# A change to a kernel

A Trainium2 kernel in Tile for eight cores. Each change is traced through the code before it is run; then its result is given, and at the end why.

## The inputs

From the reference program:

~~~python
kernel_name = 'mk_flamingo_gated_d1_seqx_r4_2bcc33'
~~~

The reference program's inputs, by name, type and shape, before any split over the cores:

~~~text
x: bfloat16 [8, 256, 512]
ctx_2048: bfloat16 [8, 256, 512]
mask_Bx1x2048_fk1: bfloat16 [8, 1, 512]
g_xattn: bfloat16 [1]
g_ffn: bfloat16 [1]
L0_xattn_Wq: bfloat16 [256, 256]
L0_xattn_bq: bfloat16 [256]
L0_xattn_Wk: bfloat16 [256, 256]
L0_xattn_bk: bfloat16 [256]
L0_xattn_Wv: bfloat16 [256, 256]
L0_xattn_bv: bfloat16 [256]
L0_ffn_Wr: bfloat16 [32, 512]
L0_ffn_U: bfloat16 [32, 512, 16]
L0_ffn_V: bfloat16 [32, 16, 512]
L0_ffn_attr: bfloat16 [32, 32]
L0_ffn_Wa: bfloat16 [1, 32]
~~~

## The kernel

This version passes the check below.

~~~python
from concourse import bass, mybir
from concourse.libnrt import PhysicalAddress
from concourse.masks import make_identity
from concourse.replica_groups import get_dma_mask_from_physical
import concourse.tile as tile
F32 = mybir.dt.float32
BF16 = mybir.dt.bfloat16
ALU = mybir.AluOpType
ACTF = mybir.ActivationFunctionType
ET = mybir.EngineType
AX = mybir.AxisListType
R8 = ("core_a", "core_b", "hbm")
T = 512
EPS = 1e-5
LIM_K, LIM_Q = 450.0, 200.0
def input_shard_spec():
    return {
        "x": (R8, None, None),
        "ctx_2048": (R8, None, None),
        "mask_Bx1x2048_fk1": (R8, None, None),
    }
def logical_to_phys(logical, node):
    for k in range(128):
        pa = PhysicalAddress.from_phys(k, node_id=node)
        if pa.to_logical() == logical:
            return pa
    raise AssertionError(logical)
def kernel(tc: tile.TileContext, ins: dict, outs: list) -> None:
    nc = tc.nc
    x_d, c_d, m_d = ins["x"], ins["ctx_2048"], ins["mask_Bx1x2048_fk1"]
    out = outs[0]
    V, G, S, P = nc.vector, nc.gpsimd, nc.scalar, nc.tensor
    FG = [(0, 128), (128, 64), (192, 64)]
    with (
        tc.sbuf_pool(name="const", bufs=1) as cp,
        tc.sbuf_pool(name="work", bufs=2) as wp,
        tc.sbuf_pool(name="epool", bufs=6) as ep,
        tc.psum_pool(name="ps_s", bufs=3) as ps_s,
        tc.psum_pool(name="ps_acc", bufs=1) as ps_acc,
        tc.psum_pool(name="ps_w", bufs=1) as ps_w,
    ):
        x_sb = cp.tile([128, 2, T], BF16, name="x_sb")
        ctx_sb = cp.tile([128, 2, T], BF16, name="ctx_sb")
        w_sb = cp.tile([128, 3, 2, 256], BF16, name="w_sb")
        nc.sync.dma_start(out=x_sb[:, 0], in_=x_d[0, 0:128, :])
        S.dma_start(out=x_sb[:, 1], in_=x_d[0, 128:256, :])
        nc.sync.dma_start(out=w_sb[:, 0], in_=ins["L0_xattn_Wk"].rearrange("(a p) c -> p a c", p=128))
        S.dma_start(out=w_sb[:, 1], in_=ins["L0_xattn_Wq"].rearrange("(a p) c -> p a c", p=128))
        nc.sync.dma_start(out=ctx_sb[:], in_=c_d[0].rearrange("(a p) t -> p a t", p=128))
        S.preload_act_table_set("natural_log_exp_and_others")
        nc.sync.dma_start(out=w_sb[:, 2], in_=ins["L0_xattn_Wv"].rearrange("(a p) c -> p a c", p=128))
        ident = cp.tile([128, 128], BF16, name="ident")
        ones = cp.tile([128, 128], BF16, name="ones")
        bpad = cp.tile([1, 2, 16, 32], BF16, name="bpad")
        wT = cp.tile([128, 2, 2, 16, 32], BF16, name="wT")
        V.memset(bpad[:], 0.0)
        V.memset(ones[:], 1.0)
        V.memset(bpad[:, 0, :, 16:17], 1.0)
        V.memset(bpad[:, 1, :, 17:18], 999424.0)
        V.memset(wT[:], 0.0)
        eps_t = cp.tile([128, 1], F32, name="eps_t")
        V.memset(eps_t[:], EPS)
        ones_t = cp.tile([128, 128], BF16, name="ones_t")
        V.memset(ones_t[:], 1.0 / T)
        bones = cp.tile([128, 4], BF16, name="bones")
        lim = cp.tile([128, 2], F32, name="lim")
        V.memset(lim[:, 0:1], LIM_K)
        V.memset(lim[:, 1:2], LIM_Q)
        mhalf = cp.tile([128, 1], F32, name="mhalf")
        V.memset(mhalf[:], -0.5)
        bvb = cp.tile([128, 256], BF16, name="bvb")
        msk = cp.tile([128, 4], BF16, name="msk")
        gg = cp.tile([128, 2], BF16, name="gg")
        for bi, nm in enumerate(("L0_xattn_bk", "L0_xattn_bq")):
            G.dma_start(out=bpad[:, bi, :, 0:16], in_=ins[nm].rearrange("(o h d) -> o h d", o=1, d=16))
        G.affine_select(ident[:], ones[:], [[-1, 128]], ALU.is_equal, 0.0, base=0, channel_multiplier=1)
        G.dma_start(out=msk[:], in_=m_d[0, 0].rearrange("(p c) -> p c", c=4))
        G.dma_start(out=bvb[:], in_=ins["L0_xattn_bv"].rearrange("(o c) -> o c", o=1).broadcast_to([128, 256]))
        G.dma_start(out=gg[:, 0:1], in_=ins["g_xattn"].rearrange("(o c) -> o c", o=1).broadcast_to([128, 1]))
        G.dma_start(out=gg[:, 1:2], in_=ins["g_ffn"].rearrange("(o c) -> o c", o=1).broadcast_to([128, 1]))
        wr_sb = cp.tile([32, T], BF16, name="wr_sb")
        nc.sync.dma_start(out=wr_sb[:], in_=ins["L0_ffn_Wr"][:, :])
        attr_sb = cp.tile([32, 32], BF16, name="attr_sb")
        nc.sync.dma_start(out=attr_sb[:], in_=ins["L0_ffn_attr"][:, :])
        wa_sb = cp.tile([32, 1], BF16, name="wa_sb")
        nc.sync.dma_start(out=wa_sb[:], in_=ins["L0_ffn_Wa"].rearrange("o a -> a o"))
        xg = []
        for g, (lo, n) in enumerate(FG[0:1]):
            xt = cp.tile([n, T], BF16, name=f"xg{g}")
            nc.sync.dma_start(out=xt[:], in_=x_d[0, lo : lo + n, :])
            xg.append(xt)
        u_sb = cp.tile([128, 32, 64], BF16, name="u_sb")
        nc.sync.dma_start(out=u_sb[:], in_=ins["L0_ffn_U"].rearrange("s (p c) r -> p s (c r)", c=4))
        v_sb = cp.tile([128, 4, T], BF16, name="v_sb")
        for qq in range(4):
            nc.sync.dma_start(
                out=v_sb[32 * qq : 32 * qq + 32],
                in_=ins["L0_ffn_V"].rearrange("s (m q) h -> q s m h", q=4)[qq],
            )
        st = cp.tile([128, 2, V.BN_STATS_DIM], F32, name="st")
        mv = cp.tile([128, 2, 2], F32, name="mv")
        xn = cp.tile([128, 2, T], BF16, name="xn")
        rstd = cp.tile([128, 2], F32, name="rstd")
        wvT = cp.tile([128, 2, 256], BF16, name="wvT")
        bias = cp.tile([128, 8], F32, name="bias")
        kT = cp.tile([128, 4, T], BF16, name="kT")
        qT = cp.tile([128, 4, T], BF16, name="qT")
        vaug = cp.tile([128, 4, 16, 17], BF16, name="vaug")
        def w_half(wi, o, pool, tag, eng):
            pt = pool.tile([128, 2, 128], BF16, name="pt", tag=tag)
            for a in range(2):
                P.transpose(pt[:, a], w_sb[:, wi, o, a * 128 : (a + 1) * 128], ident[:])
            eng(wT[:, wi, :, 8 * o : 8 * o + 8, 0:16], pt[:].rearrange("p a (h d) -> p a h d", d=16))
        def project(i, which, pool, tag, act=False):
            src = ctx_sb if which == 0 else xn
            dst = kT if which == 0 else qT
            pp = pool.tile([128, T], F32, name="pp", tag=tag)
            for a in range(2):
                P.matmul(
                    pp[:],
                    wT[:, which, a].rearrange("p h d -> p (h d)")[:, i * 128 : (i + 1) * 128],
                    src[:, a],
                    start=a == 0,
                    stop=a == 1,
                )
            kq[i, which] = pp
            if act is not None:
                evac_kq(i, which, act)
        kq = {}
        sqk = {}
        okc, okn = {}, {}
        def square(i, which, eng):
            t = cp.tile([128, T], BF16, name=f"sqk{which}{i}")
            src = (kT if which == 0 else qT)[:, i]
            eng.tensor_tensor(t[:], src, src, ALU.mult)
            sqk[i, which] = t
        def check_norms(i0):
            ch = ps_w.tile([128, 2, 2, 4, 4], F32, name="ch", tag="w")
            for w in range(2):
                for i in range(2):
                    for c in range(4):
                        P.matmul(
                            ch[:, w, i, c], sqk[i0 + i, w][:, c * 128 : (c + 1) * 128], bones[:], start=True, stop=True
                        )
            mx = cp.tile([128, 2], F32, name=f"mx{i0}")
            V.tensor_reduce(mx[:], ch[:].rearrange("p w i c j -> p w (i c j)"), AX.X, ALU.max)
            okc[i0] = cp.tile([128, 2], BF16, name=f"okc{i0}")
            V.tensor_tensor(okc[i0][:], mx[:], lim[:], ALU.is_le)
        def count_ok(i0):
            cn = ps_w.tile([1, 1], F32, name="cn", tag="w")
            for w in range(2):
                P.matmul(cn[:], okc[i0][:, w : w + 1], ones[:, 0:1], start=w == 0, stop=w == 1)
            okn[i0] = cp.tile([1, 1], mybir.dt.int32, name=f"okn{i0}")
            V.tensor_copy(okn[i0][:], cn[:])
        def evac_kq(i, which, act):
            pp = kq.pop((i, which))
            dst = kT if which == 0 else qT
            o = dst[:, i].rearrange("k (c p) -> k c p", c=4)
            r = pp[:].rearrange("k (p c) -> k c p", c=4)
            b = bias[:, 4 * which + i : 4 * which + i + 1]
            if act == "split":
                S.activation(o[:, 0:2], r[:, 0:2], ACTF.Identity, bias=b)
                V.tensor_scalar(o[:, 2:4], r[:, 2:4], b, None, ALU.add)
            elif act:
                S.activation(o, r, ACTF.Identity, bias=b)
            else:
                V.tensor_scalar(o, r, b, None, ALU.add)
        def v_weights(pool, tag):
            pt = pool.tile([128, 2, 256], BF16, name="ptv", tag=tag)
            for a in range(2):
                for o in range(2):
                    P.transpose(pt[:, a, o * 128 : (o + 1) * 128], w_sb[:, 2, o, a * 128 : (a + 1) * 128], ident[:])
            V.tensor_copy(wvT[:], pt[:])
        bvm = cp.tile([128, 4, 256], BF16, name="bvm")
        def project_v():
            pp = ps_s.tile([128, 4, 256], F32, name="ppv", tag="sp")
            for c in range(4):
                for a in range(2):
                    P.matmul(
                        pp[:, c],
                        ctx_sb[:, a].rearrange("k (p c) -> k c p", c=4)[:, c],
                        wvT[:, a],
                        start=a == 0,
                        stop=a == 1,
                    )
            return pp
        def evac_v(pp):
            for c in range(4):
                V.scalar_tensor_tensor(
                    vaug[:, c, :, 0:16],
                    pp[:, c].rearrange("p (h d) -> p h d", d=16),
                    msk[:, c : c + 1],
                    bvm[:, c].rearrange("p (h d) -> p h d", d=16),
                    ALU.mult,
                    ALU.add,
                )
        tg = cp.tile([128, 2], F32, name="tg")
        tmg = cp.tile([128, 4], F32, name="tmg")
        def gates():
            V.tensor_scalar(tg[:], tg[:], 1.0, None, ALU.add)
            V.reciprocal(tg[:], tg[:])
            V.tensor_scalar(tg[:], tg[:], -2.0, 1.0, ALU.mult, ALU.add)
            V.tensor_scalar(tmg[:], msk[:], tg[:, 0:1], None, ALU.mult)
        xc = cp.tile([128, 2, T], BF16, name="xc")
        xcT = cp.tile([128, 4, 256], BF16, name="xcT")
        wrT = cp.tile([128, 4, 32], BF16, name="wrT")
        aw = cp.tile([128, 32], F32, name="aw")
        def prep_x():
            pt = ps_w.tile([128, 2, 4, 128], BF16, name="ptx", tag="w")
            for a in range(2):
                for c in range(4):
                    P.transpose(pt[:, a, c], xc[:, a].rearrange("k (p c) -> k c p", c=4)[:, c], ident[:])
            for a in range(2):
                V.tensor_copy(xcT[:, :, a * 128 : (a + 1) * 128], pt[:, a])
        def prep_router():
            pt = ps_w.tile([128, 5, 32], BF16, name="ptr", tag="w")
            for c in range(4):
                P.transpose(pt[:, c], wr_sb[:].rearrange("k (p c) -> k c p", c=4)[:, c], ident[0:32, 0:32])
            P.transpose(pt[0:32, 4], attr_sb[:], ident[0:32, 0:32])
            V.tensor_copy(wrT[:], pt[:, 0:4])
            atT = cp.tile([32, 32], BF16, name="atT")
            V.tensor_copy(atT[:], pt[0:32, 4])
            war = cp.tile([32, 128], BF16, name="war")
            V.tensor_copy(war[:], wa_sb[:].broadcast_to([32, 128]))
            pz = ps_w.tile([128, 32], F32, name="pz", tag="w")
            P.matmul(pz[:], war[:], atT[:], start=True, stop=True)
            awl = cp.tile([128, 32], F32, name="awl")
            V.tensor_copy(awl[:], pz[:])
            S.activation(aw[:], awl[:], ACTF.Exp, scale=-1.0)
        def router_gate():
            V.tensor_scalar(aw[:], aw[:], 1.0, None, ALU.add)
            V.reciprocal(aw[:], aw[:])
        uc = cp.tile([128, 4, T], BF16, name="uc")
        def prep_u(c):
            V.tensor_copy(
                uc[:, c].rearrange("p (r s) -> p r s", r=16),
                u_sb[:, :, c * 16 : (c + 1) * 16].rearrange("p s r -> p r s"),
            )
        at_t = [cp.tile([128, 4, n], BF16, name=f"at{g}") for g, (lo, n) in enumerate(FG)]
        x2_t = [cp.tile([128, 4, n], BF16, name=f"x2_{g}") for g, (lo, n) in enumerate(FG)]
        xz_t = [cp.tile([128, 4, n], BF16, name=f"xz{g}") for g, (lo, n) in enumerate(FG)]
        sq_t = [cp.tile([128, 4, n], BF16, name=f"sq{g}") for g, (lo, n) in enumerate(FG)]
        GRP = [(0, 0), (0, 64), (1, 0), (2, 0)]
        lands = [cp.tile([n, 8, T], BF16, name=f"land{g}") for g, (lo, n) in enumerate(FG)]
        with tc.collective(
            replica_groups=[list(range(8))], shared_outs=[l[:] for l in lands], sems=3
        ) as cc:
            es = {}
            accs = {}
            def burst(n, hold=False, pre=0):
                i, c = divmod(n, 4)
                held = None
                for pair in range(2):
                    sp = ps_s.tile([128, 2, T], F32, name="sp", tag="sp")
                    if pair == 0:
                        for _ in range(pre):
                            P.matmul(sp[:, 0], ident[:], x_sb[:, 0], start=True, stop=True)
                    for jj in range(2):
                        j = pair * 2 + jj
                        P.matmul(
                            sp[:, jj],
                            kT[32 * j : 32 * j + 32, i, c * 128 : (c + 1) * 128],
                            qT[32 * j : 32 * j + 32, i, :],
                            start=True,
                            stop=True,
                        )
                    e = ep.tile([128, 2, T], BF16, name="e")
                    es[n, pair] = e
                    def act(e=e, sp=sp):
                        S.activation(e[:], sp[:], ACTF.Exp, scale=0.25)
                    if hold and pair == 1:
                        held = act
                    else:
                        act()
                return held
            def pv(n, pair, e=None, acc=None):
                i, c = divmod(n, 4)
                first = c == 0 and pair == 0
                if acc is None:
                    if first:
                        accs[i] = ps_acc.tile([128, T], F32, name="acc", tag="acc")
                    acc = accs[i]
                    e = es.pop((n, pair))
                av = acc[:, 0:272].rearrange("p (c h e) -> p c h e", c=4, h=4)
                for jj in range(2):
                    j = pair * 2 + jj
                    for tcn in range(4):
                        P.matmul(
                            av[:, tcn, j],
                            e[:, jj, tcn * 128 : (tcn + 1) * 128],
                            vaug[:, c, 4 * i + j],
                            start=first and jj == 0 and tcn == 0,
                            stop=pair == 1 and c == 3 and jj == 1 and tcn == 3,
                            skip_group_check=True,
                        )
            def normalise(i, last):
                g, off = GRP[i]
                av = accs[i][:, 0:272].rearrange("p (c h e) -> p c h e", c=4, h=4)
                at, x2 = (t[:, :, off : off + 64] for t in (at_t[g], x2_t[g]))
                r = wp.tile([128, 4, 4], F32, name="r")
                V.tensor_scalar(r[:], av[:, :, :, 16], 1e-36, None, ALU.max)
                V.reciprocal(r[:], r[:])
                V.tensor_tensor(r[:], r[:], tmg[:].unsqueeze(2).broadcast_to([128, 4, 4]), ALU.mult)
                V.tensor_tensor(
                    at.rearrange("p c (h d) -> p c h d", d=16),
                    av[:, :, :, 0:16],
                    r[:].unsqueeze(3).broadcast_to([128, 4, 4, 16]),
                    ALU.mult,
                )
                E = V if i >= 2 else G
                E.tensor_tensor(x2, at, xcT[:, :, 64 * i : 64 * i + 64], ALU.add)
            def exact_max(i0, acc):
                mrow = cp.tile([1, 2, T], BF16, name=f"mrow{i0}")
                for i in range(2):
                    nc.sync.dma_start(
                        out=mrow[:, i].rearrange("o (c p) -> o c p", c=4),
                        in_=m_d[0].rearrange("o (p c) -> o c p", c=4),
                    )
                V.tensor_scalar(mrow[:], mrow[:], 1.0, None, ALU.subtract)
                for j in range(4):
                    nc.sync.dma_start(out=kT[32 * j + 17 : 32 * j + 18, i0 : i0 + 2], in_=mrow[:])
                nm = cp.tile([128, 4, 8], BF16, name=f"nm{i0}")
                mxr = cp.tile([128, 1], F32, name=f"mxr{i0}")
                for h in range(8):
                    i, j = i0 + h // 4, h % 4
                    for c in range(4):
                        sp = ps_w.tile([128, T], F32, name="spm", tag="w")
                        P.matmul(
                            sp[:],
                            qT[32 * j : 32 * j + 32, i, c * 128 : (c + 1) * 128],
                            kT[32 * j : 32 * j + 32, i, :],
                            start=True,
                            stop=True,
                        )
                        V.tensor_reduce(mxr[:], sp[:], AX.X, ALU.max)
                        V.tensor_scalar(nm[:, c, h : h + 1], mxr[:], -1.0, None, ALU.mult)
                nt = ps_w.tile([8, 4, 128], BF16, name="nt", tag="w")
                for c in range(4):
                    P.transpose(nt[:, c], nm[:, c], ident[:])
                nms = cp.tile([8, T], BF16, name=f"nms{i0}")
                V.tensor_copy(nms[:], nt[:].rearrange("h c p -> h (c p)"))
                for h in range(8):
                    i, j = i0 + h // 4, h % 4
                    nc.sync.dma_start(out=qT[32 * j + 16 : 32 * j + 17, i], in_=nms[h : h + 1, :])
                for n in range(4 * i0, max(es)[0] + 1):
                    i, c = divmod(n, 4)
                    for pair in range(2):
                        pending = (n, pair) in es
                        e = es[n, pair] if pending else ep.tile([128, 2, T], BF16, name="e")
                        for jj in range(2):
                            j = pair * 2 + jj
                            sp = ps_w.tile([128, T], F32, name="spr", tag="w")
                            P.matmul(
                                sp[:],
                                kT[32 * j : 32 * j + 32, i, c * 128 : (c + 1) * 128],
                                qT[32 * j : 32 * j + 32, i, :],
                                start=True,
                                stop=True,
                            )
                            S.activation(e[:, jj], sp[:], ACTF.Exp, scale=0.25)
                        if not pending:
                            pv(n, pair, e=e, acc=acc)
            def guard(i0):
                engines = [ET.PE, ET.DVE, ET.Activation, ET.SP]
                ok = nc.values_load(okn[i0][:], engines=engines, min_val=0, max_val=256)
                with tc.If(ok < 256, preferred_fallthrough_block=False):
                    exact_max(i0, accs[i0])
            def ffn(g):
                lo, n = FG[g]
                last = g == 2
                at, x2, xz, sq = at_t[g], x2_t[g], xz_t[g], sq_t[g]
                def bank(shape, nm):
                    if last:
                        return ps_s.tile(shape, F32, name=nm, tag="sp")
                    return ps_w.tile(shape, F32, name=nm, tag="w")
                def attn_back(dst, start):
                    for c in range(4):
                        P.matmul(
                            dst.rearrange("k (p c) -> k c p", c=4)[:, c], at[:, c], ident[:], start=start and c == 0,
                            stop=not start and c == 3, skip_group_check=True,
                        )
                if last:
                    stt = bank([128, T], "stt")[:]
                    hub = bank([128, T], "hub")[:]
                else:
                    stt = hub = bank([128, T], "stt")[:]
                mean, sc, ss = stt[:, 0:n], stt[0:n, 128:160], stt[0:n, 160:161]
                if n == 64:
                    hu = hub[:, 192:448].rearrange("k (m t) -> k m t", m=4)
                for c in range(4):
                    P.matmul(mean, ones_t[:], at[:, c], start=c == 0, stop=c == 3)
                V.tensor_tensor(xz[:], x2[:], mean.unsqueeze(1).broadcast_to([128, 4, n]), ALU.subtract)
                V.tensor_tensor(sq[:], xz[:], xz[:], ALU.mult)
                if not last:
                    yield
                for c in range(4):
                    P.matmul(sc, xz[:, c], wrT[:, c], start=c == 0, stop=c == 3)
                for c in range(4):
                    P.matmul(ss, sq[:, c], ones_t[:, 0:1], start=c == 0, stop=c == 3)
                if n == 128:
                    scs = wp.tile([n, 33], F32, name=f"scs{g}")
                    V.tensor_copy(scs[:], stt[0:n, 128:161])
                    sc, ss = scs[:, 0:32], scs[:, 32:33]
                def hidden(hu, ms=range(4)):
                    for m in ms:
                        for c in range(4):
                            P.matmul(
                                hu[:, m],
                                uc[:, c, m * 128 : (m + 1) * 128],
                                xz[:, c],
                                start=c == 0,
                                stop=c == 3,
                            )
                if last:
                    hidden(hu)
                rs = wp.tile([n, 1], F32, name=f"rs{g}")
                if last:
                    S.activation(rs[:], ss, ACTF.Ln, bias=eps_t[0:n])
                    S.activation(rs[:], rs[:], ACTF.Exp, scale=-0.5)
                else:
                    var = wp.tile([n, 1], F32, name=f"var{g}")
                    V.tensor_scalar(var[:], ss, EPS, None, ALU.add)
                    G.tensor_tensor(rs[:], var[:], mhalf[0:n], ALU.pow)
                m8 = wp.tile([n, 8], F32, name=f"m8{g}")
                V.max(m8[:], sc)
                d = wp.tile([n, 32], F32, name=f"d{g}")
                V.tensor_scalar(d[:], sc, m8[:, 0:1], None, ALU.subtract)
                if not last:
                    yield
                p = wp.tile([n, 32], F32, name=f"p{g}")
                z = wp.tile([n, 1], F32, name=f"z{g}")
                S.activation(p[:], d[:], ACTF.Exp, scale=rs[:], accum_out=z[:])
                hus = wp.tile([128, 4, n], BF16, name=f"hus{g}")
                if g == 1:
                    yield
                if not last:
                    if n == 128:
                        hu = bank([128, 4, n], "hu")[:]
                    hidden(hu)
                V.tensor_copy(hus[:], hu)
                if last:
                    gx = hub[:, 448 : 448 + n]
                    xa = ps_acc.tile([n, T], F32, name="xa", tag="acc")[:]
                    P.matmul(xa, ident[:, 64:128], x_sb[:, 1], start=True, stop=False, skip_group_check=True)
                    attn_back(xa, False)
                    xs = wp.tile([n, T], F32, name=f"xs{g}")
                    S.copy(xs[:], xa)
                elif g == 0:
                    yield
                mp = wp.tile([n, 4, 32], BF16, name=f"mp{g}")
                s2 = wp.tile([n, 1], F32, name=f"s2{g}")
                ga = wp.tile([n, 1], F32, name=f"ga{g}")
                junk = wp.tile([n, 32], F32, name=f"junk{g}")
                hg = wp.tile([128, 4, n], BF16, name=f"hg{g}")
                V.scalar_tensor_tensor(
                    mp[:],
                    sc.unsqueeze(1).broadcast_to([n, 4, 32]),
                    m8[:, 1:2],
                    p[:].unsqueeze(1).broadcast_to([n, 4, 32]),
                    ALU.is_ge,
                    ALU.mult,
                    accum_out=s2[:],
                )
                def expand(src):
                    P.matmul(gx, src[:].rearrange("k q s -> k (q s)"), ident[0:n, 0:n], start=True, stop=True)
                    V.tensor_tensor(hg[:], gx.unsqueeze(1).broadcast_to([128, 4, n]), hus[:], ALU.mult)
                if last:
                    expand(mp)
                V.scalar_tensor_tensor(junk[:], mp[:, 0], 4.0, aw[0:n], ALU.mult, ALU.mult, accum_out=ga[:])
                rr = wp.tile([n, 1], F32, name=f"rr{g}")
                co = wp.tile([n, 1], F32, name=f"co{g}")
                rt = wp.tile([n, 1], F32, name=f"rt{g}")
                V.scalar_tensor_tensor(rr[:], z[:], 4e-8, s2[:], ALU.mult, ALU.add)
                V.tensor_tensor(rt[:], rs[:], tg[0:n, 1:2], ALU.mult)
                V.reciprocal(rr[:], rr[:])
                V.tensor_tensor(rt[:], rt[:], rr[:], ALU.mult)
                V.scalar_tensor_tensor(co[:], ga[:], 0.8, rr[:], ALU.mult, ALU.mult)
                V.scalar_tensor_tensor(co[:], co[:], 3.6, rt[:], ALU.add, ALU.mult)
                if not last:
                    mpc = wp.tile([n, 4, 32], BF16, name=f"mpc{g}")
                    V.tensor_scalar(mpc[:], mp[:], co[:], None, ALU.mult)
                    yield
                    gx = bank([128, n], "gx")[:]
                    expand(mpc)
                    yield
                y = bank([n, T], "y")
                yo = wp.tile([n, T], BF16, name=f"yo{g}")
                if g == 1:
                    P.matmul(y[:], ident[:, 0:64], x_sb[:, 1], start=True, stop=False, skip_group_check=True)
                    attn_back(y[:], False)
                    yield
                elif g == 0:
                    attn_back(y[:], True)
                for m in range(4):
                    P.matmul(y[:], hg[:, m], v_sb[:, m], start=last and m == 0, stop=m == 3, skip_group_check=True)
                if last:
                    V.scalar_tensor_tensor(yo[:], y[:], co[:], xs[:], ALU.mult, ALU.add)
                elif g == 1:
                    S.copy(yo[:], y[:])
                else:
                    V.tensor_tensor(yo[:], y[:], xg[g][:], ALU.add)
                send(g, yo)
            def send(g, yo):
                lo, n = FG[g]
                sem = cc.sems[g]
                for arm in tc.SwitchCoreId([ET.Pool, ET.SP], n=128):
                    base = arm.logical - arm.logical % 8
                    rank = arm.logical % 8
                    pas = [logical_to_phys(base + r, arm.node_id_4) for r in range(8)]
                    masks = [get_dma_mask_from_physical(pa.phys, pas[0].phys) for pa in pas]
                    if rank:
                        cc.remote_dma(
                            lands[g][:, rank],
                            yo[:],
                            remote_sem=sem,
                            pid=pas[0].pnc,
                            routing_id=pas[0].rid,
                            dma_engine_mask=masks[rank],
                        )
                    else:
                        if g == 0:
                            cc.wait_entry_barrier(synchronizes=[l[:] for l in lands])
                        nc.sync.dma_start(out=out[0, lo : lo + n, :], in_=yo[:])
                        cc.wait_inc(sem, sum(bin(m).count("1") for m in masks[1:]), acquire=[lands[g][:]])
                        nc.sync.dma_start(
                            out=out[1:8, lo : lo + n, :].rearrange("b t h -> t b h"), in_=lands[g][:, 1:8]
                        )
            with tc.manual_schedule(engines={ET.PE, ET.DVE, ET.Activation}):
                warm = ps_w.tile([128, T], F32, name="warm", tag="w")
                def warm_up(k):
                    for _ in range(k):
                        P.matmul(warm[:, 0:128], ones[:], ones[:], start=True, stop=True)
                warm_up(26)
                V.bn_stats(st[:, 0], x_sb[:, 0])
                V.bn_stats(st[:, 1], x_sb[:, 1])
                for a in range(2):
                    V.bn_aggr(mv[:, a], st[:, a : a + 1])
                S.activation(rstd[:], mv[:, :, 1], ACTF.Ln, bias=eps_t[:])
                S.activation(rstd[:], rstd[:], ACTF.Exp, scale=-0.5)
                w_half(0, 0, ps_s, "sp", V.tensor_copy)
                w_half(1, 0, ps_s, "sp", S.copy)
                warm_up(4)
                for a in range(2):
                    V.tensor_scalar(xn[:, a], x_sb[:, a], mv[:, a, 0:1], rstd[:, a : a + 1], ALU.subtract, ALU.mult)
                project(0, 0, ps_s, "sp", act=None)
                warm_up(2)
                bps = ps_acc.tile([128, 8], F32, name="bps", tag="acc")
                for n in range(8):
                    P.matmul(
                        bps[:, n : n + 1],
                        bpad[:, n // 4].rearrange("o h d -> o (h d)")[:, (n % 4) * 128 : (n % 4 + 1) * 128],
                        ones[0:1, 0:1],
                        start=True,
                        stop=True,
                    )
                S.copy(bias[:], bps[:])
                evac_kq(0, 0, False)
                project(0, 1, ps_s, "sp", act=True)
                v_weights(ps_w, "w")
                for c in range(4):
                    G.tensor_copy(vaug[:, c, :, 16], msk[:, c : c + 1].broadcast_to([128, 16]))
                    V.tensor_scalar(bvm[:, c], bvb[:], msk[:, c : c + 1], None, ALU.mult)
                G.affine_select(bones[:], ones[:, 0:4], [[-32, 4]], ALU.is_ge, 0.0, base=0, channel_multiplier=1)
                G.affine_select(bones[:], bones[:], [[32, 4]], ALU.is_ge, 0.0, base=15, channel_multiplier=-1)
                burst(0)
                ppv = project_v()
                w_half(0, 1, ps_w, "w", V.tensor_copy)
                w_half(1, 1, ps_acc, "acc", V.tensor_copy)
                evac_v(ppv)
                for a in range(2):
                    V.tensor_scalar(xc[:, a], x_sb[:, a], mv[:, a, 0:1], None, ALU.subtract)
                def dummy(k):
                    wd = ps_w.tile([128, T], F32, name="wd", tag="w")
                    for _ in range(k):
                        P.matmul(wd[:], ident[:], x_sb[:, 0], start=True, stop=True)
                gens = {}
                def step(g):
                    def run():
                        if g not in gens:
                            gens[g] = ffn(g)
                        next(gens[g], None)
                    return run
                def proj(i, w):
                    return lambda: project(i, w, ps_w, "w")
                def u(c):
                    return lambda: prep_u(c)
                def gate_exp():
                    S.activation(tg[:], gg[:], ACTF.Exp, scale=2.0)
                def sqr(i, w, eng):
                    return lambda: square(i, w, eng)
                fill = {
                    0: [proj(1, 0), gate_exp, sqr(0, 0, G), sqr(0, 1, G), sqr(1, 0, G)],
                    1: [proj(1, 1), sqr(1, 1, V)],
                    2: [gates, prep_router],
                    3: [lambda: count_ok(0), prep_x, u(0), u(1)],
                    4: [proj(2, 0), sqr(2, 0, G)],
                    5: [proj(2, 1), sqr(2, 1, G), u(2), u(3)],
                    6: [proj(3, 0), sqr(3, 0, G), router_gate],
                    7: [proj(3, 1), sqr(3, 1, V)],
                    9: [],
                    10: [step(0)],
                    11: [step(0)],
                    12: [step(0)],
                    13: [step(1)],
                    14: [step(1)],
                    15: [lambda: dummy(2)],
                }
                late = {
                    2: [lambda: check_norms(0)],
                    3: [lambda: guard(0)],
                    8: [lambda: check_norms(2), lambda: count_ok(2), step(0)],
                    9: [step(0), lambda: guard(2)],
                    11: [step(0)],
                    13: [step(1)],
                    15: [step(1), step(1)],
                }
                for n in range(16):
                    if n == 14:
                        step(1)()
                    held = burst(n + 1, hold=n == 10, pre={7: 1, 8: 2, 9: 2, 10: 1}.get(n, 0)) if n < 15 else None
                    edge = n > 0 and n % 4 == 0
                    if edge:
                        pv(n - 1, 1)
                        normalise(n // 4 - 1, False)
                    for f in fill.get(n, []):
                        f()
                    if held:
                        held()
                    if n > 1 and n % 4 == 1:
                        pv(n - 1, 0)
                    if n > 0 and not edge:
                        pv(n - 1, 1)
                    if not edge:
                        pv(n, 0)
                    for f in late.get(n, []):
                        f()
                pv(15, 1)
                step(1)()
                normalise(3, True)
                step(2)()
~~~

## The check

Each version is built for the chip and then run in the instruction-level simulator with its race detector on. The run must end, and the outputs must be finite and agree with the reference within bounds. A version can fail by a data race, a semaphore race, a deadlock, NaN or inf, wrong values, a read of memory that it has not written, or a refusal by the build. The simulator fills memory that was never written with NaN and refuses most reads of bytes that still belong to an earlier tile. Tile gives a tile its slot at its first write; tiles of one tag take their slots in the order in which the code first writes them, while other ready work may be reordered; a deadlock over slots is found when the kernel is built. The race detector takes semaphore waits and drains, with what follows from them, as order. Queue order serves between TensorE's matmuls and transposes, except in the row-tile case below; on another engine it does not order a compute instruction's write after an earlier compute instruction's read, whatever the distance. It also counts as data races, when nothing orders them, two engines on one PSUM bank and 32-partition quadrant, reads included; two matmuls from different row tiles of one tiling mode into one bank and quadrant; and two Pool instructions in which different Q7 cores both read or both write the same 16 partitions, the cores being counted from each operand's start partition. A wait on an engine's compute instruction covers its earlier compute instructions. Most reads of SBUF or PSUM bytes last written under another tensor's name are refused, padding included.

## Change 1, to the kernel above

~~~diff
--- before.py
+++ after.py
@@ -232,7 +232,7 @@
             V.reciprocal(aw[:], aw[:])
         uc = cp.tile([128, 4, T], BF16, name="uc")
         def prep_u(c):
-            V.tensor_copy(
+            G.tensor_copy(
                 uc[:, c].rearrange("p (r s) -> p r s", r=16),
                 u_sb[:, :, c * 16 : (c + 1) * 16].rearrange("p s r -> p r s"),
             )
@@ -380,11 +380,13 @@
                             stop=not start and c == 3, skip_group_check=True,
                         )
                 if last:
-                    stt = bank([128, T], "stt")[:]
+                    st2 = bank([128, 2, T], "stt")
+                    stt, sst = st2[:, 0], st2[:, 1]
                     hub = bank([128, T], "hub")[:]
                 else:
                     stt = hub = bank([128, T], "stt")[:]
-                mean, sc, ss = stt[:, 0:n], stt[0:n, 128:160], stt[0:n, 160:161]
+                    sst = stt
+                mean, sc, ss = stt[:, 0:n], stt[0:n, 128:160], sst[0:n, 160:161]
                 if n == 64:
                     hu = hub[:, 192:448].rearrange("k (m t) -> k m t", m=4)
                 for c in range(4):
@@ -592,11 +594,12 @@
                     0: [proj(1, 0), gate_exp, sqr(0, 0, G), sqr(0, 1, G), sqr(1, 0, G)],
                     1: [proj(1, 1), sqr(1, 1, V)],
                     2: [gates, prep_router],
-                    3: [lambda: count_ok(0), prep_x, u(0), u(1)],
-                    4: [proj(2, 0), sqr(2, 0, G)],
-                    5: [proj(2, 1), sqr(2, 1, G), u(2), u(3)],
-                    6: [proj(3, 0), sqr(3, 0, G), router_gate],
-                    7: [proj(3, 1), sqr(3, 1, V)],
+                    3: [lambda: count_ok(0)],
+                    4: [proj(2, 0), sqr(2, 0, G), u(0)],
+                    5: [proj(2, 1), sqr(2, 1, G), u(1)],
+                    6: [proj(3, 0), sqr(3, 0, G), router_gate, u(2)],
+                    7: [proj(3, 1), sqr(3, 1, V), u(3)],
+                    8: [lambda: check_norms(2)],
                     9: [],
                     10: [step(0)],
                     11: [step(0)],
@@ -607,9 +610,10 @@
                 }
                 late = {
                     2: [lambda: check_norms(0)],
-                    3: [lambda: guard(0)],
-                    8: [lambda: check_norms(2), lambda: count_ok(2), step(0)],
-                    9: [step(0), lambda: guard(2)],
+                    3: [lambda: guard(0), prep_x],
+                    8: [lambda: count_ok(2)],
+                    9: [lambda: guard(2), step(0)],
+                    10: [step(0)],
                     11: [step(0)],
                     13: [step(1)],
                     15: [step(1), step(1)],
~~~

### Trace

1. The hunks in order.
 - `prep_u`: the copy of `u_sb` into `uc[:, c]` moves from `V` to `G`. Both are const SBUF tiles in BF16.
 - `ffn` bank choice: for `last`, `stt` becomes half 0 of a new `st2` of [128, 2, T] F32 under tag "sp", and `sst` is half 1. For other groups `sst = stt`. `ss` now comes from `sst`.
 - `fill`: `prep_x` leaves entry 3. `u(0)` to `u(3)` go to entries 4, 5, 6, 7. `check_norms(2)` goes to the new entry 8.
 - `late`: `prep_x` follows `guard(0)` at 3. Entry 8 keeps only `count_ok(2)`. Entry 9 runs `guard(2)` and then `step(0)`. A new entry 10 runs `step(0)`.

2. Is the copy legal on Pool? `u_sb` is a [128, 32, 64] SBUF tile, read as p r s with r = 16 and s = 32. `uc[:, c]` is [128, 512] in SBUF, split as (16, 32). Shapes agree, dtype is BF16 on both sides, and neither operand is PSUM, which the Trainium skill's GPSIMD page forbids to Pool. Both start at partition 0, so core k reads and writes only partitions 16k to 16k+15. Two copies write different c and overlap nothing.

3. Who orders the Pool writes of `uc` before their reads? The reader is `hidden`, with `uc[:, c, m * 128 : (m + 1) * 128]` on TensorE for all c. For g = 0 it is traced in the third piece of `ffn(0)`. The last write, `u(3)`, is traced in `fill` 7. The third piece now runs in `late` 10 (step 6), so every write comes before every read in the trace. The dependency is a read-after-write on a tracked tile across engines, so a semaphore wait is generated. Nothing rewrites `uc` afterwards. `u_sb` is filled by one sync DMA traced far earlier, and the Pool copy gets its own wait on it.

4. Can the added Pool work make a cycle? Pool's neighbours here are `sqr(2, 0, G)`, `sqr(2, 1, G)`, `sqr(3, 0, G)` and the `x2` adds of `normalise(0)` and `normalise(1)`. `prep_u` waits only for an input DMA, never for PE, DVE or ACT. A square placed behind it starts later, and `check_norms(2)` waits longer, but no wait points backwards. Later Pool items are the `pow` for `rs` and the arms of `send`, traced later still. The guard's If names PE, DVE, Activation and SP, and `exact_max` never touches `uc` or `u_sb`. Only time changes.

5. Does `prep_x` still come before its reader? `xcT` is read by `normalise(0)`, called at n = 4 after `pv(3, 1)`. `late` 3 runs at the end of n = 3, so both `V.tensor_copy(xcT...)` lines are traced first; the Pool add waits on them. `xc` was written before the loop. The tile `ptx` is 2*4*128*2 = 2048 bytes, one bank, in the single "w" slot. Order of "w" tiles there: `cn` from `count_ok(0)` in `fill` 3, the tiles of `exact_max(0)` inside the If, `ptx`, then `pp` of `proj(2, 0)` in `fill` 4. Each earlier one is drained by a V or ACT read before the next first write. `ptx`'s eight transposes fill all of what V reads.

6. How many pieces does `ffn(0)` have, and how many calls remain? Its yields: after `sq`; after `d`; after `hus` (the `elif g == 0`); after `mpc`; after `expand`. That is five yields, six calls. Calls now: `late` 9, `fill` 10, `late` 10, `fill` 11, `late` 11, `fill` 12, which is six. So `send(0)` still happens at `fill` 12. `ffn(1)` yields after `sq`, `d`, `p`, `mpc`, `expand`, and the first half of `y`: seven calls. They are `fill` 13, `late` 13, the head of 14, `fill` 14, two in `late` 15, and one after `pv(15, 1)`. Seven, unchanged.

7. Does any "w" tile fall between two pieces that share one? `stt` of g = 0 is first written in `late` 9, after `guard(2)` and all its "w" tiles. It is read last by `V.tensor_copy(scs[:], ...)` in `fill` 10; between them only `burst(11)`, in "sp", runs. `hu` lives within `late` 10, `gx` within `late` 11, and `y` within `fill` 12. No "w" writer stands between. `dummy` is only at n = 15, where fill order is unchanged. The one-buffer pool is therefore not asked for two live tiles.

8. What of `hold=n == 10`? The held exponent now runs before `p` of g = 0, because `p` moved to `late` 10, after `held()`. In `fill` 10, piece two gives PE `sc` and `ss`, gives V `scs`, `var`, `m8`, `d`, and gives Pool the `pow`. None waits for the held activation. At `late` 10 ACT then runs `p`, waiting for Pool's `rs` and V's `d`, both already issued. `hidden` on PE needs `uc`, `xz` and the "w" bank freed by `scs`. `burst(12)` waits for "sp" slots freed by exponents already ahead on ACT. No loop of waits.

9. Are the squares ready for the earlier `check_norms(2)`? It needs `sqk` (2,0), (2,1), (3,0), (3,1), put in the dictionary at `fill` 4, 5, 6, 7. `fill` 8 is later. `okc[2]` exists before `count_ok(2)` in `late` 8, and `okn[2]` before `guard(2)` in `late` 9. "ch" is drained by `tensor_reduce` before `cn` takes the slot.

10. Does `guard(2)` see the same `es` and `accs`? At n = 9 before `late`, `burst(10)` has run, and `pv(8, 0)`, `pv(8, 1)`, `pv(9, 0)` have run. Pending are (9, 1), (10, 0), (10, 1): three of the six "e" slots. The If retakes (8, 0), (8, 1), (9, 0). `accs[2]` was created by `pv(8, 0)`. `step(0)` changes none of these, so swapping it behind the guard alters neither set.

11. Does `st2` fit, and do three "sp" tiles suffice? It is 4096 bytes, two banks, exactly the size of `sp`. `ps_s` stays at 6 banks, with one each in the other pools: eight. In the single call of `step(2)` the "sp" tiles are `st2`, `hub`, `y`: three slots. All earlier "sp" tiles are freed by the exponents of `burst(15)` and before. `xa` takes "acc" after `normalise(3)` read the accumulator. No wrap, no deadlock.

12. Are the split banks written before being read, and free of conflicts? `ss` is written by four matmuls with `start=c == 0` into `sst[0:64, 160:161]`, then read by the ACT `Ln`. `mean` and `sc` keep bank 0; `sc`'s start clears bits only, and `mean` has already been consumed, since `sc` needs `xz`. V reads `sc` in bank 0 while ACT reads `ss` in bank 1. The Trainium skill's PSUM page makes collisions a matter of bank and quadrant, so two banks are safe. `hidden` writes `hub`, another slot. For g = 0 and 1, `sst` is `stt`, so `scs` over 128:161 still holds both.

13. Weighing: every moved producer remains before its consumer, the step counts match, and slots and banks suffice. The riskiest new access is the Pool write of `uc` beside the TensorE read in `hidden`; it closes with `u(3)` in `fill` 7 against the first `hidden` in `late` 10, joined by a generated wait. The forecast is that the version passes.

Verdict before the run: it passes the check (chance of passing: 88 in 100).

### Result

The version passed the check.

## Why change 1 passed

A near version deadlocked:

~~~text
concourse.bass_interp.DeadlockException: Deadlock detected!
Tile cn_988 (needed by I-989, InstMatmult from kernel.py::152) is waiting for a slot of tag 'w' of pool 'ps_w' (bufs=1); all of that tag's slots are held by stt_969.
If the tiles on a line above must be live at the same time, raise bufs= for their tag or give some of them another tag.
Core 0, ins I-990, InstMatmult from kernel.py::152 deadlocked waiting for instruction I-989, InstMatmult from kernel.py::152 to start in instruction I-990
Core 0, ins I-992, InstTensorCopy from kernel.py::154 deadlocked waiting for instruction I-990, InstMatmult from kernel.py::152 to complete in instruction I-992
[cut]
~~~

From that version to this one:

~~~diff
--- before.py
+++ after.py
@@ -597,8 +597,9 @@
                     3: [lambda: count_ok(0)],
                     4: [proj(2, 0), sqr(2, 0, G), u(0)],
-                    5: [proj(2, 1), sqr(2, 1, G), u(1), prep_x],
+                    5: [proj(2, 1), sqr(2, 1, G), u(1)],
                     6: [proj(3, 0), sqr(3, 0, G), router_gate, u(2)],
                     7: [proj(3, 1), sqr(3, 1, V), u(3)],
-                    9: [lambda: count_ok(2)],
+                    8: [lambda: check_norms(2)],
+                    9: [],
                     10: [step(0)],
                     11: [step(0)],
@@ -610,7 +611,8 @@
                 late = {
                     2: [lambda: check_norms(0)],
-                    3: [lambda: guard(0)],
-                    8: [lambda: check_norms(2), step(0)],
+                    3: [lambda: guard(0), prep_x],
+                    8: [lambda: count_ok(2)],
                     9: [lambda: guard(2), step(0)],
+                    10: [step(0)],
                     11: [step(0)],
                     13: [step(1)],
~~~

The weak place is the single "w" slot of `ps_w`, which `bufs=1` gives. The rule is settled for Tile: a tile of that tag gets its slot at its first write, in code order, and must wait until the earlier one is released. The message shows one such wait.

The near version wrote `stt` in `step(0)` of `late` 8, then ran `count_ok(2)` in `fill` 9. The second piece of `ffn(0)`, whose `V.tensor_copy(scs[:], stt[0:n, 128:161])` ends the use of `stt`, came only in `late` 9. So `cn` waited for a slot whose release stood behind `cn` in the PE order. The message names the waiting tile and the holder: `cn_988`, "all of that tag's slots are held by stt_969".

Here `check_norms(2)` is in `fill` 8 and `8: [lambda: count_ok(2)]` in `late`, so `ch` and `cn` are drained before `stt` is written by `9: [lambda: guard(2), step(0)]`. `fill` 9 is empty, and between that first piece and the `scs` copy in `fill` 10 only `burst(11)` writes new tiles, none of them under "w".

The near version also had `prep_x` in `fill` 5, after `normalise(0)` at n = 4 reads `xcT`. Its build stopped first, so that likely unwritten read was not run; `late` 3 now puts `prep_x` ahead.

On a chip. No chip run of this version is shown, and a pass in the simulator leaves that open.

The trace in hindsight. Step 7 decided it: from `late` 9 to the `scs` copy in `fill` 10 no other "w" tile is first written; the near version put `cn` into the matching gap, there from `late` 8 to `late` 9. Step 9 adds that `ch` is drained before `cn`, and step 5 places `prep_x` before `normalise(0)`. Step 13 ranked the `uc` copy as riskiest, while the near run shows the "w" order to be the narrower place.

One detail of step 12 is false: `scs` is made only under `if n == 128:`, so only for g = 0. For g = 1, n is 64, and V reads `sc` and `ss` straight from the one `stt` bank, as before the change. The conclusion of the step stands.

The six calls of `ffn(0)`, the seven of `ffn(1)` and the three "sp" tiles of `step(2)` recount as stated. The pass settles for the checker that the Pool copies and the split banks raise no race. None of the steps rested on left-out lines.

To carry over. When calls that first-write tiles of a one-slot tag are moved between pieces of a generator, list that tag's first writes in code order and check that each tile's last reader is issued before the next first write. Check also that a moved producer such as `prep_x` still precedes its reader.
